# A change to a kernel

A Trainium2 kernel in raw Bass. Each change is traced through the code before it is run; then its result is given, and at the end why.

## The kernel

This version passes the check below. Parts that the changes do not touch are left out, as marked.

~~~python
from contextlib import ExitStack, contextmanager
import concourse.bass as bass
from concourse import mybir
F32 = mybir.dt.float32
BF16 = mybir.dt.bfloat16
U32 = mybir.dt.uint32
I32 = mybir.dt.int32
ACT = mybir.ActivationFunctionType
ALU = mybir.AluOpType
AX = mybir.AxisListType
P = 128
D = 256
DC = D // P
S = 1024
TS = S // P
DIN = 512
FC = DIN // P
E0 = 8
# ... lines 19 to 27 left out
QC = 512
NQC = S // QC
KQ = QC // P
GT = 4
GTOK = GT * P
# ... lines 33 to 43 left out
def at(buf, k):
    if isinstance(k, int):
        return buf[:, k]
    return buf[:, bass.ds(k, 1)].squeeze(1)
def row_bcast(ap, n, shape):
    return ap.unsqueeze(1).to_broadcast(shape)
# ... lines 50 to 52 left out
    def sb(self, name, shape, dt=F32):
        return self.ctx.enter_context(self.nc.sbuf_tensor(self.prefix + name, shape, dt))
    def ps(self, name, shape, dt=F32):
        return self.ctx.enter_context(self.nc.psum_tensor(self.prefix + name, shape, dt))
    def sem(self, name):
        self.sems.append(self.nc.alloc_semaphore(self.prefix + name))
        return self.sems[-1]
    def free_sems(self):
        self.nc.all_engine_barrier()
        self.nc.clear_and_free_semaphores(self.sems)
        self.nc.all_engine_barrier()
@contextmanager
def only_if(eng, flag):
    if flag is None:
        yield
    else:
        value = eng.value_load(flag, min_val=0, max_val=1)
        with eng.If(value == 1):
            yield
        with eng.Else():
            eng.nop()
        eng.nop()
def norm_stats(dve, rows, stats, moments):
    for t in range(GT):
        dve.bn_stats(stats[:, t, :], rows(t))
    dve.drain()
    for t in range(GT):
        last = dve.bn_aggr(moments[:, t, :], stats[:, t, :])
    return last
def norm_rstd(pool, moments, var_eps, rstd, eps, minus_half):
    pool.tensor_tensor(var_eps, moments[:, :, 1], eps, ALU.add)
    pool.drain()
    return pool.tensor_tensor(rstd, var_eps, minus_half, ALU.pow)
def norm_apply(dve, out, rows, moments, rstd):
    for t in range(GT):
        last = dve.tensor_scalar(out[:, t, :], rows(t), moments[:, t, 0:1], rstd[:, t:t + 1], ALU.subtract, ALU.mult)
    return last
def token_pass(nc, io, const, stage, mix, src, fallback, dst):
    n_groups = io["tokens"] // GTOK
    pre = f"t{stage}_"
# ... lines 93 to 103 stand in the diff
        best_at = m.sb("best_at", [P, GT, 8], U32)
        chosen0, chosen1 = m.sb("chosen0", [P, GT, E0]), m.sb("chosen1", [P, GT, E0])
        tally = m.sb("tally", [P, GT, E0])
        tally_p = m.sb("tally_p", [P, E0])
        any_keep = m.sb("any_keep", [P, 1])
# ... lines 109 to 144 stand in the diff
            return v[g] if isinstance(g, int) else v[bass.ds(g, 1)].squeeze(0)
        ctx.callback(m.free_sems)
        block = ctx.enter_context(nc.Block())
        @block.sync
        def _(sp):
            def load_from(v):
                def load(g):
                    sp.dma_start(at(x, g % 4), dram_at(v, g)).then_inc(loaded, 16)
# ... lines 153 to 174 stand in the diff
                    sp.dma_start(buf[:], io[name].rearrange("(c p) e -> p c e", p=P)).then_inc(weights, 16)
                for buf, name in ((b_in, "b_in"), (b_g, "b_g"), (b_sp, "b_sp"), (b_out, "b_out"),
                                  (norm_w, "norm_w"), (norm_b, "norm_b")):
                    sp.dma_start(buf[:], io[name]).then_inc(weights, 16)
            if fallback is None:
                run(load_from(src_g))
            else:
                kept = sp.value_load(const["flag"][0:1, stage - 1:stage], min_val=0, max_val=1)
                with sp.If(kept == 1):
                    run(load_from(fb_g))
                with sp.Else():
                    run(load_from(src_g))
                sp.nop()
            if mix:
                sp.wait_ge(stored, 16 * n_groups)
        n_weights = 16 * (10 if mix else 1)
        @block.tensor
        def _(pe):
            pe.wait_ge(weights, n_weights)
            if mix:
                for c in range(DC):
                    for j in range(FC):
                        last = pe.matmul(psG[c][:], w_inT[:, j, c * P:(c + 1) * P], w_g[:, j, :],
                                         start=(j == 0), stop=(j == FC - 1))
                for f in range(FC):
                    for j in range(FC):
                        last = pe.matmul(ps_log[:, f:f + 1], w_g[:, j, f * P:(f + 1) * P], b_in[:, j:j + 1],
# ... lines 202 to 218 stand in the diff
                pe.wait_ge(group_done, g + 1)
                pe.sem_inc(log_waited, 1)
                for t in range(GT):
                    last = pe.transpose(ps_log[:, t * E0:(t + 1) * E0], logT[:, t * P:(t + 1) * P],
                                        const["ident"][0:E0, 0:E0])
                last.then_inc(log_ready, 1)
            def mix_gate(g):
                pe.wait_ge(xnT_ready, (g + 1) * DC)
                for f in range(FC):
                    pe.wait_ge(gate_silu, g * FC + f + 1)
                    for c in range(DC):
                        last = pe.matmul(psG[f % 2][:], w_ig[:, c, f * P:(f + 1) * P], xnT[:, c, :],
                                         start=(c == 0), stop=(c == DC - 1))
                    last.then_inc(gate_ready, 1)
            def mix_out(g):
                for t in range(GT):
                    if t == 0:
                        pe.wait_ge(gate_silu, (g + 1) * FC + 2)
                    if t % 2 == 0:
                        pe.wait_ge(r_ready, g * 2 + t // 2 + 1)
                    for f in range(FC):
                        last = pe.matmul(psY[t // 2][:, t % 2, :], silu[:, f, t * P:(t + 1) * P], w_so[:, f, :],
                                         start=(f == 0), stop=(f == FC - 1))
                    if t % 2:
# ... lines 243 to 263 stand in the diff
            pe.matmul(ps_logT[:, 0:E0], const["ones"][:], tally_p[:], start=True, stop=True).then_inc(summed, 1)
        @block.scalar
        def _(act):
            if mix:
                act.wait_ge(folded_pe, 1)
                for c in range(DC):
                    act.activation(w_ig[:, c, :], psG[c][:], ACT.Copy).then_inc(folded, 1)
            def copy_turned(g, done_sem, out, out_ready):
                for c in range(DC):
                    act.wait_ge(done_sem, g * DC + c + 1)
                    act.activation(out[:, c, :], psT[c][:], ACT.Copy).then_inc(out_ready, 1)
            def copy_logT(g):
                act.wait_ge(logT_ready, g + 1)
                act.activation(logT[:], ps_logT[0:E0, :], ACT.Copy).then_inc(logT_copied, 1)
            def silus(g):
                for f in range(FC):
                    act.wait_ge(gate_ready, g * FC + f + 1)
# ... lines 281 to 287 stand in the diff
                act.wait_ge(folded, 4)
                copy_turned(0, turned, xnT, xnT_ready)
                silus(0)
# ... lines 291 to 299 stand in the diff
            def rstd_of(g, ready, mom, ve, rs, done_sem):
                pool.wait_ge(ready, g + 1)
                norm_rstd(pool, mom, ve[:], rs[:], const["eps"][:], const["minus_half"][:]).then_inc(done_sem, 1)
            def shifted(g):
                pool.wait_ge(xn_ready, g + 1)
# ... lines 305 to 328 stand in the diff
                dve.wait_ge(folded_pe, 1)
                dve.tensor_tensor(b_ig[:], ps_log[:, 0:FC], b_g[:], ALU.add).then_inc(folded, 1)
                dve.sem_inc(r_ready, 2)
            dve.memset(tally[:], 0.0)
            dve.sem_inc(group_done, 1)
            def normalise(g):
                dve.wait_ge(loaded, g * 16 + 16)
                rows = lambda t: at(x, g % 4)[:, t, :]
                norm_stats(dve, rows, stats, moments).then_inc(moments_ready, 1)
                dve.wait_ge(rstd_ready, g + 1)
                if not isinstance(g, int) or g > 0:
                    dve.wait_ge(turned, g * DC)
                    if mix:
                        dve.wait_ge(shifted_ready, g)
                norm_apply(dve, xn, rows, moments, rstd).then_inc(xn_ready, 1)
            def mix_sums(g):
                dve.wait_ge(shifted_ready, g + 1)
                for u in range(GT // 2):
                    dve.wait_ge(mixed, g * 2 + u + 1)
                    dve.tensor_tensor(r[:, 2 * u:2 * u + 2, :], psY[u][:], at(xn_b, g % 2)[:, 2 * u:2 * u + 2, :],
                                      ALU.add).then_inc(r_ready, 1)
                dve.drain()
                norm_stats(dve, lambda t: r[:, t, :], stats2, moments2).then_inc(moments2_ready, 1)
                dve.wait_ge(rstd2_ready, g + 1)
                for t in range(GT):
                    dve.tensor_scalar(r[:, t, :], r[:, t, :], moments2[:, t, 0:1], rstd2[:, t:t + 1],
                                      ALU.subtract, ALU.mult)
                dve.drain()
# ... lines 357 to 367 stand in the diff
                dve.drain()
                for t in range(GT):
                    dve.max(best[:, t, :], logits[:, t, :])
                dve.drain()
                for t in range(GT):
                    dve.max_index(best_at[:, t, :], best[:, t, :], logits[:, t, :])
                dve.drain()
                for k, chosen in ((0, chosen0), (1, chosen1)):
                    dve.tensor_tensor(chosen[:], const["iota0"][:], best_at[:, :, k:k + 1].to_broadcast([P, GT, E0]),
                                      ALU.is_equal)
                dve.drain()
                dve.tensor_tensor(tally[:], tally[:], chosen0[:], ALU.add)
# ... lines 380 to 397 stand in the diff
            dve.wait_ge(summed, 1)
            keep = const["keep"][:, stage, :]
            dve.tensor_scalar(keep, ps_logT[:, 0:E0], float(io["cap"]), None, ALU.is_le)
            dve.drain()
            dve.tensor_reduce(any_keep[:], keep, AX.X, ALU.max)
            dve.drain()
            dve.tensor_copy(const["flag"][:, stage:stage + 1], any_keep[:])
def moe_pass(nc, io, const, stage, src, dst):
    n_groups = io["tokens"] // GTOK
    with ExitStack() as ctx:
        m = Pools(nc, ctx, f"e{stage}_")
        x, xn, xnT = m.sb("x", [P, GT, D]), m.sb("xn", [P, GT, D]), m.sb("xnT", [P, DC, GTOK])
        stats, moments = m.sb("stats", [P, GT, 6]), m.sb("moments", [P, GT, 2])
        var_eps, rstd = m.sb("var_eps", [P, GT]), m.sb("rstd", [P, GT])
        gate = m.sb("gate", [P, DC, E0])
        w1, w2 = m.sb("w1", [P, E0, DC, D]), m.sb("w2", [P, E0, DC, D])
        b1, b2 = m.sb("b1", [P, E0, DC]), m.sb("b2", [P, E0, D])
        logits, share = m.sb("logits", [P, GT, E0]), m.sb("share", [P, GT, E0])
        best, best_at = m.sb("best", [P, GT, 8]), m.sb("best_at", [P, GT, 8], U32)
        chosen0, chosen1 = m.sb("chosen0", [P, GT, E0]), m.sb("chosen1", [P, GT, E0])
        total, inv_total = m.sb("total", [P, GT]), m.sb("inv_total", [P, GT])
        hidden, y = m.sb("hidden", [P, DC, GTOK]), m.sb("y", [P, 2, D])
        psT = [m.ps(f"psT{c}", [P, GTOK]) for c in range(DC)]
        psH = [m.ps(f"psH{c}", [P, GTOK]) for c in range(DC)]
        psY = [m.ps(f"psY{u}", [P, 2, D]) for u in range(2)]
        ps_log = m.ps("ps_log", [P, 512])
        weights, loaded, stored = m.sem("weights"), m.sem("loaded"), m.sem("stored")
        slot_waited = m.sem("slot_waited")
        moments_ready, rstd_ready, xn_ready = m.sem("moments_ready"), m.sem("rstd_ready"), m.sem("xn_ready")
        turned, xnT_ready, log_ready = m.sem("turned"), m.sem("xnT_ready"), m.sem("log_ready")
        gap_ready, exp_ready = m.sem("gap_ready"), m.sem("exp_ready")
        hidden_made, silu_made = m.sem("hidden_made"), m.sem("silu_made")
        y_made, y_taken, x_new = m.sem("y_made"), m.sem("y_taken"), m.sem("x_new")
        src_g, dst_g = (a.rearrange("(g t p) d -> g p t d", t=GT, p=P) for a in (src, dst))
        flag = const["flag"][0:1, stage:stage + 1]
        ctx.callback(m.free_sems)
        block = ctx.enter_context(nc.Block())
        @block.sync
        def _(sp):
            with only_if(sp, flag):
                sp.dma_start(gate[:], io["gate0T"].rearrange("(c p) e -> p c e", p=P)).then_inc(weights, 16)
                sp.dma_start(w1[:], io["w1T"].rearrange("e (c p) f -> p e c f", p=P)).then_inc(weights, 16)
                sp.dma_start(w2[:], io["w2T"].rearrange("e (c p) f -> p e c f", p=P)).then_inc(weights, 16)
                sp.dma_start(b1[:], io["b1"]).then_inc(weights, 16)
                sp.dma_start(b2[:], io["b2"]).then_inc(weights, 16)
                with sp.Fori(0, n_groups) as g:
                    sp.dma_start(x[:], src_g[bass.ds(g, 1)].squeeze(0)).then_inc(loaded, 16)
                    sp.wait_ge(x_new, g + 1)
                    sp.dma_start(dst_g[bass.ds(g, 1)].squeeze(0), x[:]).then_inc(stored, 16)
                    sp.wait_ge(stored, g * 16 + 16)
                    sp.sem_inc(slot_waited, 1)
        @block.tensor
        def _(pe):
            with only_if(pe, flag):
                pe.wait_ge(weights, 80)
                with pe.Fori(0, n_groups) as g:
                    pe.wait_ge(xn_ready, g + 1)
                    for c in range(DC):
                        for t in range(GT):
                            last = pe.transpose(psT[c][:, t * P:(t + 1) * P], xn[:, t, c * P:(c + 1) * P],
                                                const["ident"][:])
                        last.then_inc(turned, 1)
                    pe.wait_ge(xnT_ready, g * DC + DC)
                    for t in range(GT):
                        for c in range(DC):
                            last = pe.matmul(ps_log[:, t * E0:(t + 1) * E0], xnT[:, c, t * P:(t + 1) * P],
                                             gate[:, c, :], start=(c == 0), stop=(c == DC - 1))
                    last.then_inc(log_ready, 1)
                    for e in range(E0):
                        n = g * (E0 * 2) + e * 2
                        for f in range(DC):
                            pe.wait_ge(silu_made, n + f + 1)
                            for c in range(DC):
                                last = pe.matmul(psH[f][:], w1[:, e, c, f * P:(f + 1) * P], xnT[:, c, :],
# ... lines 472 to 483 left out
        def _(act):
            with only_if(act, flag):
                act.sem_inc(silu_made, 2)
                act.wait_ge(weights, 80)
                with act.Fori(0, n_groups) as g:
                    for c in range(DC):
                        act.wait_ge(turned, g * DC + c + 1)
                        act.activation(xnT[:, c, :], psT[c][:], ACT.Copy).then_inc(xnT_ready, 1)
                    act.wait_ge(gap_ready, g + 1)
                    act.activation(share[:], share[:], ACT.Exp).then_inc(exp_ready, 1)
                    for e in range(E0):
                        n = g * (E0 * 2) + e * 2
# ... lines 496 to 501 left out
        def _(pool):
            with only_if(pool, flag):
                with pool.Fori(0, n_groups) as g:
                    pool.wait_ge(moments_ready, g + 1)
                    norm_rstd(pool, moments, var_eps[:], rstd[:], const["eps"][:],
                              const["minus_half"][:]).then_inc(rstd_ready, 1)
        @block.vector
        def _(dve):
            with only_if(dve, flag):
                dve.sem_inc(y_taken, 2)
                dve.wait_ge(weights, 80)
                with dve.Fori(0, n_groups) as g:
                    rows = lambda t: x[:, t, :]
                    dve.wait_ge(loaded, g * 16 + 16)
                    norm_stats(dve, rows, stats, moments).then_inc(moments_ready, 1)
                    dve.wait_ge(rstd_ready, g + 1)
                    norm_apply(dve, xn, rows, moments, rstd).then_inc(xn_ready, 1)
                    dve.wait_ge(log_ready, g + 1)
                    dve.tensor_copy(logits[:], ps_log[:, 0:GT * E0])
# ... lines 521 to 526 left out
                    dve.tensor_tensor(share[:], logits[:], best[:, :, 0:1].to_broadcast([P, GT, E0]), ALU.subtract)\
                       .then_inc(gap_ready, 1)
                    dve.drain()
                    for k, chosen in ((0, chosen0), (1, chosen1)):
                        dve.tensor_tensor(chosen[:], const["iota0"][:],
                                          best_at[:, :, k:k + 1].to_broadcast([P, GT, E0]), ALU.is_equal)
                    dve.drain()
                    dve.tensor_tensor(chosen0[:], chosen0[:], chosen1[:], ALU.add)
                    dve.drain()
                    dve.tensor_tensor(chosen0[:], chosen0[:],
                                      row_bcast(const["keep"][:, stage, :], GT, [P, GT, E0]), ALU.mult)
                    dve.wait_ge(exp_ready, g + 1)
                    dve.tensor_reduce(total[:], share[:], AX.X, ALU.add)
                    dve.drain()
                    dve.tensor_tensor(share[:], share[:], chosen0[:], ALU.mult)
                    dve.reciprocal(inv_total[:], total[:])
                    dve.drain()
                    dve.tensor_scalar(inv_total[:], inv_total[:], 0.5, None, ALU.mult)
                    dve.drain()
                    dve.tensor_tensor(share[:], share[:], inv_total[:].unsqueeze(2).to_broadcast([P, GT, E0]),
                                      ALU.mult)
                    for e in range(E0):
                        for u in range(2):
                            dve.wait_ge(y_made, g * (E0 * 2) + e * 2 + u + 1)
                            dve.tensor_tensor(y[:], psY[u][:], row_bcast(b2[:, e, :], 2, [P, 2, D]), ALU.add)\
                               .then_inc(y_taken, 1)
                            dve.drain()
                            for t in range(2):
                                dve.tensor_scalar(y[:, t, :], y[:, t, :], share[:, 2 * u + t, e:e + 1], None, ALU.mult)
                            dve.drain()
                            last = dve.tensor_tensor(x[:, 2 * u:2 * u + 2, :], x[:, 2 * u:2 * u + 2, :], y[:], ALU.add)
                            if e == E0 - 1 and u == 1:
                                last.then_inc(x_new, 1)
# ... lines 560 to 562 left out
PREP = {
    2: [("stats", 0)], 3: [("stats", 1), ("norm", 0)], 4: [("turn", 0)], 5: [("turn", 1)], 6: [("norm", 1)],
    7: [("turn", 2), ("bias", 0)], 8: [("turn", 3)], 9: [("zg", 0)], 10: [("zg", 1)], 11: [("zg", 2)],
    12: [("zg", 3)], 13: [("route", 0)], 15: [("weigh", 0)], 17: [("zturn", 0)], 18: [("zturn", 1)],
    19: [("y", 0)], 20: [("y", 1)], 21: [("y", 2), ("stats", 2)], 22: [("y", 3), ("norm", 2)],
    23: [("turn", 4), ("stats", 3)], 24: [("turn", 5)], 25: [("norm", 3)], 26: [("turn", 6)], 27: [("turn", 7)],
# ... lines 569 to 574 left out
POST = {
    0: [("wo", 0)], 1: [("wo", 1)], 2: [("wo", 2), ("stats", 0)], 3: [("wo", 3)], 4: [("stats", 1), ("norm", 0)],
    6: [("turn", 0)], 7: [("turn", 1)], 8: [("norm", 1)], 9: [("turn", 2), ("bias", 0)], 10: [("turn", 3)],
    11: [("zg", 0)], 12: [("zg", 1)], 13: [("zg", 2)], 14: [("zg", 3)], 15: [("route", 0)], 17: [("weigh", 0)],
    19: [("zturn", 0)], 20: [("zturn", 1)], 21: [("y", 0)], 22: [("y", 1)], 23: [("y", 2)], 24: [("y", 3)],
    25: [("store", 0)],
}
BANKED = {"turn", "zg", "zturn", "y", "qk", "v", "wo", "denom"}
# ... lines 583 to 607 left out
def row_max_pass(nc, io, const):
    NB = io["tokens"] // S
    with ExitStack() as ctx:
# ... lines 611 to 616 left out
        turned = m.ps("turned", [P, QC])
        rows_loaded, part_stored, tabled = m.sem("rows_loaded"), m.sem("part_stored"), m.sem("tabled")
        scored, maxed, max_ready = m.sem("scored"), m.sem("maxed"), m.sem("max_ready")
        max_turned, part_ready, waited = m.sem("max_turned"), m.sem("part_ready"), m.sem("waited")
        parts_r = io["parts"].rearrange("b a c e (i g j) t -> b g a (c e i) (j t)", g=NHG, j=HG)
        shift_w = io["shift"].rearrange("b c (g j) (u p) -> b g (j u) c p", j=HG, p=P)
        flag = const["flag"][0:1, 2:3]
# ... lines 624 to 627 left out
        def _(sp):
            with only_if(sp, flag):
                with sp.Fori(0, NB) as b:
                    for hg in range(NHG):
                        src = parts_r[bass.ds(b, 1)].squeeze(0)[hg]
                        for a, buf in ((0, q_rows), (1, k_rows)):
                            for slot, c, n in RUNS[a]:
                                sp.dma_start(buf[slot * HD:(slot + n) * HD].rearrange("r h t -> r (h t)"),
# ... lines 636 to 641 left out
                        sp.sem_inc(waited, 1)
        @block.gpsimd
        def _(pool):
            with only_if(pool, flag):
# ... lines 646 to 653 left out
                pool.sem_inc(tabled, 1)
        @block.tensor
        def _(pe):
            with only_if(pe, flag):
                pe.wait_ge(tabled, 1)
                with pe.Fori(0, NB) as b:
                    for hg in range(NHG):
# ... lines 661 to 674 left out
                        pe.transpose(turned[0:NSC, 0:P], row_max[:], const["ident"][:]).then_inc(max_turned, 1)
        @block.vector
        def _(dve):
            with only_if(dve, flag):
                with dve.Fori(0, NB) as b:
                    for hg in range(NHG):
# ... lines 681 to 687 left out
                        dve.sem_inc(max_ready, 1)
                        dve.wait_ge(max_turned, b * NHG + hg + 1)
                        dve.tensor_scalar(row_maxT[:], turned[0:NSC, 0:P], -1.0, None, ALU.mult)
# ... lines 691 to 693 left out
                        dve.tensor_tensor(rest[:], row_maxT[:], part[:, 0, :], ALU.subtract)
# ... lines 695 to 697 left out
                        dve.tensor_tensor(part[:, 2, :], rest[:], part[:, 1, :], ALU.subtract).then_inc(part_ready, 1)
def sequence_pass(nc, io, const, shifted):
    NB = io["tokens"] // S
    n_rows = ROWS + (3 if shifted else 0)
    per_rows = 16 * (8 if shifted else 7)
    flag = const["flag"][0:1, 2:3] if shifted else None
    with ExitStack() as ctx:
        m = Pools(nc, ctx, "r_" if shifted else "s_")
        x = m.sb("x", [P, 3, TS, D])
        w_ag, w_base, w_b = m.sb("w_ag", [P, DC, NZG]), m.sb("w_base", [P, DC, D]), m.sb("w_b", [P, D])
        half_b = m.sb("half_b", [P, D])
        w_qk = m.sb("w_qk", [P, 2, DC, D])
        w_v, w_o = m.sb("w_v", [P, DC, D]), m.sb("w_o", [P, NHG, D])
# ... lines 711 to 726 left out
        class Side:
            def __init__(self, name, norms):
                self.norms = norms
                self.xn, self.xnT = m.sb(name + "xn", [P, GT, D]), m.sb(name + "xnT", [P, DC, S])
                self.stats = [m.sb(f"{name}stats{g}", [P, GT, 6]) for g in range(2)]
                self.moments = [m.sb(f"{name}moments{g}", [P, GT, 2]) for g in range(2)]
                self.var_eps, self.rstd = m.sb(name + "var_eps", [P, 2, GT]), m.sb(name + "rstd", [P, 2, GT])
# ... lines 734 to 739 left out
                self.moments_ready, self.rstd_ready = m.sem(name + "moments_ready"), m.sem(name + "rstd_ready")
                self.xn_ready = m.sem(name + "xn_ready")
# ... lines 742 to 744 left out
        weights, tabled, halved = m.sem("weights"), m.sem("tabled"), m.sem("halved")
# ... lines 746 to 758 left out
        x_out = io["out"].rearrange("(b t p) d -> b p t d", t=TS, p=P)
        parts_w = io["parts"].rearrange("b a c e r t -> b a c r e t")
        parts_r = io["parts"].rearrange("b a c e (i h) t -> b a (c e i) (h t)", h=H)
        def dram_at(vw, b):
            return vw[b] if isinstance(b, int) else vw[bass.ds(b, 1)].squeeze(0)
# ... lines 764 to 777 left out
        def _(sp):
            with only_if(sp, flag):
                bank_b = Uses()
                sp.sem_inc(x_stored, 16)
                for buf, name in ((w_ag, "w_agT"), (w_base, "w_baseT"), (w_v, "w_vT")):
                    sp.dma_start(buf[:], io[name].rearrange("(c p) e -> p c e", p=P)).then_inc(weights, 16)
                sp.dma_start(w_qk[:, 0], io["w_qT"].rearrange("(c p) e -> p c e", p=P)).then_inc(weights, 16)
                sp.dma_start(w_qk[:, 1], io["w_kT"].rearrange("(c p) e -> p c e", p=P)).then_inc(weights, 16)
                for buf, name in ((w_b, "w_b"), (half_b, "base_b"), (cos, "cos"), (sin, "sin")):
                    sp.dma_start(buf[:], io[name]).then_inc(weights, 16)
                sp.wait_ge(tabled, 1)
                for hg in range(NHG):
                    for j in range(HG):
                        h = hg * HG + j
                        sp.dma_start(w_o[32 * j:32 * j + HD, hg, :],
                                     io["w_oT"][h * HD:(h + 1) * HD, :]).then_inc(weights, 16)
                def rows(b, hg):
# ... lines 795 to 798 left out
                    for a, buf in ((0, q_rows), (1, k_rows)):
                        for slot, c, n in RUNS[a]:
                            sp.dma_start(buf[slot * HD:(slot + n) * HD, k, :, :].rearrange("r h t -> r (h t)"),
                                         dram_at(parts_r, b)[a, c * HD:(c + n) * HD, span]).then_inc(rows_loaded[k], 16)
# ... lines 803 to 805 left out
                def store_part(b, j, c):
                    a, g = j % 2, j // 2
                    sp.wait_ge(part_ready[c], b * 4 + j + 1)
                    sp.dma_start(dram_at(parts_w, b)[a, c, :, :, g * QC:(g + 1) * QC], part[c][:]).then_inc(part_stored[c], 16)
                def iteration(b, p, q):
                    for s in range(STEPS + 1):
                        if s == 0 and p is not None:
                            if not isinstance(p, int) or p >= 3:
                                sp.wait_ge(x_stored, (p - 1) * 16)
                            sp.dma_start(at(x, p % 3), dram_at(x_in, p)).then_inc(x_loaded, 16)
# ... lines 816 to 829 left out
                        if q is not None:
                            for kind, _ in POST.get(s, ()):
                                if kind in BANKED:
                                    bank_b.next()
                                if kind == "store":
                                    sp.wait_ge(post.free, bank_b.so_far() + 1)
                                    sp.dma_start(dram_at(x_out, q), at(x, q % 3)).then_inc(x_stored, 16)
# ... lines 837 to 843 left out
        def _(pe):
            with only_if(pe, flag):
# ... lines 846 to 849 left out
                def side_item(side, uses, kind, k, b):
                    if kind in BANKED:
                        fill(side, uses)
                    if kind == "turn":
                        g, c = k // 2, k % 2
                        pe.wait_ge(side.xn_ready, b * side.norms + g + 1)
# ... lines 856 to 955 left out
                pe.wait_ge(weights, 16 * (9 + H))
# ... lines 957 to 960 left out
                pe.sem_inc(used, 2)
# ... lines 962 to 972 left out
        def _(act):
            with only_if(act, flag):
# ... lines 975 to 1023 left out
                for p in range(2):
                    act.sem_inc(exped[p], 1)
                sequences(act, iteration, bank_a, bank_b)
        @block.gpsimd
        def _(pool):
            with only_if(pool, flag):
                bank_a, bank_b = Uses(), Uses()
                def side_item(side, uses, kind, k, b):
                    if kind in BANKED:
                        uses.next()
                    if kind == "stats":
                        pool.wait_ge(side.moments_ready, b * side.norms + k + 1)
                        norm_rstd(pool, side.moments[k % 2], side.var_eps[:, k % 2], side.rstd[:, k % 2],
                                  const["eps"][:], const["minus_half"][:]).then_inc(side.rstd_ready, 1)
                    if kind == "bias":
                        pool.wait_ge(side.xn_ready, b * side.norms + 2)
                        pool.tensor_tensor(at(x, b % 3), at(x, b % 3), row_bcast(half_b[:], TS, [P, TS, D]),
                                           ALU.add).then_inc(side.biased, 1)
                    if kind == "high":
# ... lines 1043 to 1046 left out
                        pool.tensor_tensor(turned_qk[:, 1, :], rope[:, 1, :], rope[:, 3, :], ALU.add).then_inc(rotated, 1)
                    if kind == "mid":
# ... lines 1049 to 1051 left out
                        pool.tensor_tensor(rest[:], turned_qk[:], part[0][:], ALU.subtract).then_inc(rest_ready, 1)
                    if kind == "low":
# ... lines 1054 to 1056 left out
                        pool.tensor_tensor(part[2][:], rest[:], part[1][:], ALU.subtract).then_inc(part_ready[2], 1)
                def iteration(b, p, q):
                    for s in range(STEPS + 1):
# ... lines 1060 to 1065 left out
                        if b is not None and s in DENOM_AT:
# ... lines 1067 to 1069 left out
                            pool.tensor_tensor(seen[:, 1, :], seen[:, 1, :], recip[:], ALU.add).then_inc(checked, 1)
# ... lines 1071 to 1087 left out
                pool.sem_inc(tabled, 1)
                sequences(pool, iteration, bank_a, bank_b)
                pool.drain()
                pool.sem_inc(seen_ready, 1)
        @block.vector
        def _(dve):
            with only_if(dve, flag):
                bank_a, bank_b = Uses(), Uses()
                def side_item(side, uses, kind, k, b):
                    n = uses.next() if kind in BANKED else None
                    xb = at(x, b % 3)
                    if kind == "stats":
# ... lines 1100 to 1103 left out
                        rows = lambda t: at(x, b % 3)[:, GT * g + t, :]
                        norm_stats(dve, rows, side.stats[g], side.moments[g]).then_inc(side.moments_ready, 1)
                    if kind == "norm":
                        g = k % 2
                        dve.wait_ge(side.rstd_ready, b * side.norms + k + 1)
# ... lines 1109 to 1111 left out
                        rows = lambda t: at(x, b % 3)[:, GT * g + t, :]
                        norm_apply(dve, side.xn, rows, side.moments[g], side.rstd[:, g]).then_inc(side.xn_ready, 1)
# ... lines 1114 to 1154 left out
                    if kind in ("y", "wo"):
# ... lines 1156 to 1158 left out
                        tiles = xb[:, 2 * k:2 * k + 2, :]
# ... lines 1160 to 1205 left out
                dve.wait_ge(weights, 16 * (9 + H))
# ... lines 1207 to 1210 left out
                dve.sem_inc(halved, 1)
                dve.sem_inc(prep.free, 1)
                dve.sem_inc(post.free, 1)
                dve.sem_inc(copied, 2)
# ... lines 1215 to 1231 left out
def build(nc, io):
    with ExitStack() as nc_ctx:
        m = Pools(nc, nc_ctx, "c_")
        const = {
# ... lines 1236 to 1260 left out
def _layouts(inp):
    import numpy as np
    c = np.ascontiguousarray
    def rows(a):
# ... lines 1265 to 1288 left out
def kernel(**inputs):
# ... lines 1290 to 1297 left out
    io = {name: nc.dram_tensor(name, a.shape, mybir.dt.from_np(a.dtype), kind="ExternalInput").ap()
# ... lines 1299 to 1301 left out
    for name in ("x_moe", "x_mix"):
        io[name] = nc.dram_tensor(name, (tokens, D), F32).ap()
    io["parts"] = nc.dram_tensor("parts", (shape[0], 2, 3, 2, P, S), BF16).ap()
    io["shift"] = nc.dram_tensor("shift", (shape[0], 3, H, S), BF16).ap()
    io["out"] = nc.dram_tensor("out", (tokens, D), F32, kind="ExternalOutput").ap()
# ... lines 1307 to 1309 left out
~~~

## The check

Each version is built for the chip and then run in the instruction-level simulator with its race detector on. The run must end, and the outputs must be finite and agree with the reference within bounds. A version can fail by a data race, a semaphore race, a deadlock, NaN or inf, wrong values, a read of memory that it has not written, or a refusal by the build. The simulator fills memory that was never written with NaN and refuses most reads of bytes that still belong to an earlier tile.

## Change 1, to the kernel above

~~~diff
--- before.py
+++ after.py
@@ -93,11 +93,8 @@
     with ExitStack() as ctx:
         m = Pools(nc, ctx, pre)
         x = m.sb("x", [P, 4, GT, D])
-        xn = m.sb("xn", [P, GT, D])
-        xnT = m.sb("xnT", [P, DC, GTOK])
-        stats, moments = m.sb("stats", [P, GT, 6]), m.sb("moments", [P, GT, 2])
-        var_eps, rstd = m.sb("var_eps", [P, GT]), m.sb("rstd", [P, GT])
-        gate = m.sb("gate", [P, DC, E0])
+        xT = m.sb("xT", [P, DC, GTOK])
+        gate, gate_sum = m.sb("gate", [P, DC, E0]), m.sb("gate_sum", [P, E0])
         logT = m.sb("logT", [E0, GTOK])
         logits = m.sb("logits", [P, GT, E0])
         best = m.sb("best", [P, GT, 8])
@@ -109,36 +106,34 @@
         psT = [m.ps(f"psT{c}", [P, GTOK]) for c in range(DC)]
         ps_logT = m.ps("ps_logT", [P, GTOK])
         ps_log = m.ps("ps_log", [P, 512])
-        loaded, weights = m.sem("loaded"), m.sem("weights")
-        moments_ready, rstd_ready = m.sem("moments_ready"), m.sem("rstd_ready")
-        xn_ready, turned, xnT_ready = m.sem("xn_ready"), m.sem("turned"), m.sem("xnT_ready")
+        loaded, weights, centred = m.sem("loaded"), m.sem("weights"), m.sem("centred")
+        gate_summed, x_turned, xT_ready = m.sem("gate_summed"), m.sem("x_turned"), m.sem("xT_ready")
         logT_ready, logT_copied = m.sem("logT_ready"), m.sem("logT_copied")
         log_ready, group_done, log_waited = m.sem("log_ready"), m.sem("group_done"), m.sem("log_waited")
-        tally_ready, summed, flagged = m.sem("tally_ready"), m.sem("summed"), m.sem("flagged")
+        x_waited = m.sem("x_waited")
+        tally_ready, summed, waited = m.sem("tally_ready"), m.sem("summed"), m.sem("waited")
         if mix:
             w_inT, w_g = m.sb("w_inT", [P, FC, D]), m.sb("w_g", [P, FC, DIN])
             b_in, b_g, b_sp = m.sb("b_in", [P, FC]), m.sb("b_g", [P, FC]), m.sb("b_sp", [P, FC])
             w_out = m.sb("w_out", [P, FC, D])
             b_out, norm_w, norm_b = m.sb("b_out", [P, D]), m.sb("norm_w", [P, D]), m.sb("norm_b", [P, D])
             w_ig, b_ig, w_so = m.sb("w_ig", [P, DC, DIN]), m.sb("b_ig", [P, FC]), m.sb("w_so", [P, FC, D])
+            xn, xnT = m.sb("xn", [P, GT, D]), m.sb("xnT", [P, DC, GTOK])
             xn_b, x_b = m.sb("xn_b", [P, 2, GT, D]), m.sb("x_b", [P, 2, GT, D])
-            silu = m.sb("silu", [P, FC, GTOK])
-            r = m.sb("r", [P, GT, D])
-            xn3, xn3T = m.sb("xn3", [P, GT, D]), m.sb("xn3T", [P, DC, GTOK])
+            silu, r = m.sb("silu", [P, FC, GTOK]), m.sb("r", [P, GT, D])
+            stats, moments = m.sb("stats", [P, GT, 6]), m.sb("moments", [P, GT, 2])
             stats2, moments2 = m.sb("stats2", [P, GT, 6]), m.sb("moments2", [P, GT, 2])
-            stats3, moments3 = m.sb("stats3", [P, GT, 6]), m.sb("moments3", [P, GT, 2])
+            var_eps, rstd = m.sb("var_eps", [P, GT]), m.sb("rstd", [P, GT])
             var_eps2, rstd2 = m.sb("var_eps2", [P, GT]), m.sb("rstd2", [P, GT])
-            var_eps3, rstd3 = m.sb("var_eps3", [P, GT]), m.sb("rstd3", [P, GT])
             psG = [m.ps(f"psG{k}", [P, GTOK]) for k in range(2)]
             psY = [m.ps(f"psY{k}", [P, 2, D]) for k in range(2)]
             folded_pe, folded = m.sem("folded_pe"), m.sem("folded")
+            moments_ready, rstd_ready, xn_ready = m.sem("moments_ready"), m.sem("rstd_ready"), m.sem("xn_ready")
+            turned, xnT_ready = m.sem("turned"), m.sem("xnT_ready")
             shifted_ready, gate_ready, gate_silu = m.sem("shifted_ready"), m.sem("gate_ready"), m.sem("gate_silu")
             mixed, r_ready, x_new = m.sem("mixed"), m.sem("r_ready"), m.sem("x_new")
             moments2_ready, rstd2_ready = m.sem("moments2_ready"), m.sem("rstd2_ready")
-            moments3_ready, rstd3_ready = m.sem("moments3_ready"), m.sem("rstd3_ready")
-            xn3_ready, turned3, xn3T_ready = m.sem("xn3_ready"), m.sem("turned3"), m.sem("xn3T_ready")
             stored, slot_waited = m.sem("stored"), m.sem("slot_waited")
-        rT, rT_ready = (xn3T, xn3T_ready) if mix else (xnT, xnT_ready)
         src_g, dst_g, fb_g = (None if a is None else a.rearrange("(g t p) d -> g p t d", t=GT, p=P)
                               for a in (src, dst, fallback))
         def dram_at(v, g):
@@ -153,22 +148,30 @@
                 return load
             def run(load):
                 def slot_done(g):
+                    sp.wait_ge(x_turned, (g + 1) * DC)
+                    sp.sem_inc(waited, 1)
+                    if mix:
+                        sp.wait_ge(stored, g * 16 + 16)
+                        sp.sem_inc(slot_waited, 1)
+                def store(g):
                     if mix:
                         sp.wait_ge(x_new, g + 1)
                         sp.dma_start(dram_at(dst_g, g), at(x, g % 4)).then_inc(stored, 16)
-                        sp.wait_ge(stored, g * 16 + 16)
-                        sp.sem_inc(slot_waited, 1)
-                    else:
-                        sp.wait_ge(xn_ready, g + 1)
-                load(0)
-                sp.wait_ge(loaded, 16)
-                load(1)
-                with sp.Fori(0, n_groups - 2) as g:
-                    slot_done(g)
-                    sp.wait_ge(loaded, g * 16 + 32)
-                    load(g + 2)
-                slot_done(n_groups - 2)
-                slot_done(n_groups - 1)
+                for g in range(3):
+                    if g:
+                        sp.wait_ge(loaded, g * 16)
+                    load(g)
+                store(0)
+                sp.wait_ge(loaded, 48)
+                load(3)
+                with sp.Fori(1, n_groups - 3) as g:
+                    slot_done(g - 1)
+                    store(g)
+                    sp.wait_ge(loaded, g * 16 + 48)
+                    load(g + 3)
+                for g in range(n_groups - 3, n_groups):
+                    slot_done(g - 1)
+                    store(g)
             sp.dma_start(gate[:], io["gate0T"].rearrange("(c p) e -> p c e", p=P)).then_inc(weights, 16)
             if mix:
                 for buf, name in ((w_inT, "w_inT"), (w_g, "w_g"), (w_out, "w_out")):
@@ -202,17 +205,30 @@
                                          start=(j == 0), stop=(j == FC - 1))
                 last.then_inc(folded_pe, 1)
                 pe.wait_ge(folded, 4)
-            def turn(src_tile, g, ready, done_sem):
-                pe.wait_ge(ready, g + 1)
+            for c in range(DC):
+                last = pe.matmul(ps_logT[:, 0:E0], const["ones"][:], gate[:, c, :], start=(c == 0), stop=(c == DC - 1))
+            last.then_inc(gate_summed, 1)
+            pe.wait_ge(centred, 1)
+            def turn(tiles, done_sem):
                 for c in range(DC):
                     for t in range(GT):
-                        last = pe.transpose(psT[c][:, t * P:(t + 1) * P], src_tile[:, t, c * P:(c + 1) * P],
+                        last = pe.transpose(psT[c][:, t * P:(t + 1) * P], tiles[:, t, c * P:(c + 1) * P],
                                             const["ident"][:])
                     last.then_inc(done_sem, 1)
+            def turn_x(g):
+                if mix:
+                    pe.wait_ge(x_new, g + 1)
+                else:
+                    pe.wait_ge(loaded, g * 16 + 16)
+                    pe.sem_inc(x_waited, 1)
+                turn(at(x, g % 4), x_turned)
+            def turn_xn(g):
+                pe.wait_ge(xn_ready, g + 1)
+                turn(xn, turned)
             def log_parts(g):
-                pe.wait_ge(rT_ready, (g + 1) * DC)
+                pe.wait_ge(xT_ready, (g + 1) * DC)
                 for c in range(DC):
-                    last = pe.matmul(ps_logT[0:E0, :], gate[:, c, :], rT[:, c, :], start=(c == 0), stop=(c == DC - 1))
+                    last = pe.matmul(ps_logT[0:E0, :], gate[:, c, :], xT[:, c, :], start=(c == 0), stop=(c == DC - 1))
                 last.then_inc(logT_ready, 1)
             def log_turn(g):
                 pe.wait_ge(logT_copied, g + 1)
@@ -243,21 +259,21 @@
                         last.then_inc(mixed, 1)
             if not mix:
                 with pe.Fori(0, n_groups) as g:
-                    turn(xn, g, xn_ready, turned)
+                    turn_x(g)
                     log_parts(g)
                     log_turn(g)
             else:
-                turn(xn, 0, xn_ready, turned)
+                turn_xn(0)
                 mix_gate(0)
                 mix_out(0)
                 with pe.Fori(1, n_groups) as g:
-                    turn(xn, g, xn_ready, turned)
+                    turn_xn(g)
                     mix_gate(g)
                     mix_out(g)
-                    turn(xn3, g - 1, xn3_ready, turned3)
+                    turn_x(g - 1)
                     log_parts(g - 1)
                     log_turn(g - 1)
-                turn(xn3, n_groups - 1, xn3_ready, turned3)
+                turn_x(n_groups - 1)
                 log_parts(n_groups - 1)
                 log_turn(n_groups - 1)
             pe.wait_ge(tally_ready, 1)
@@ -281,7 +297,7 @@
                     act.activation(silu[:, f, :], psG[f % 2][:], ACT.Silu, bias=b_ig[:, f:f + 1]).then_inc(gate_silu, 1)
             if not mix:
                 with act.Fori(0, n_groups) as g:
-                    copy_turned(g, turned, xnT, xnT_ready)
+                    copy_turned(g, x_turned, xT, xT_ready)
                     copy_logT(g)
             else:
                 act.sem_inc(gate_silu, 2)
@@ -291,9 +307,9 @@
                 with act.Fori(1, n_groups) as g:
                     copy_turned(g, turned, xnT, xnT_ready)
                     silus(g)
-                    copy_turned(g - 1, turned3, xn3T, xn3T_ready)
+                    copy_turned(g - 1, x_turned, xT, xT_ready)
                     copy_logT(g - 1)
-                copy_turned(n_groups - 1, turned3, xn3T, xn3T_ready)
+                copy_turned(n_groups - 1, x_turned, xT, xT_ready)
                 copy_logT(n_groups - 1)
         @block.gpsimd
         def _(pool):
@@ -305,24 +321,29 @@
                 pool.tensor_tensor(at(xn_b, g % 2), xn[:], row_bcast(b_out[:], GT, [P, GT, D]), ALU.add)
                 pool.tensor_tensor(at(x_b, g % 2), at(x, g % 4), row_bcast(norm_b[:], GT, [P, GT, D]),
                                    ALU.add).then_inc(shifted_ready, 1)
-            if not mix:
-                with pool.Fori(0, n_groups) as g:
-                    rstd_of(g, moments_ready, moments, var_eps, rstd, rstd_ready)
-            else:
-                pool.wait_ge(weights, n_weights)
-                rstd_of(0, moments_ready, moments, var_eps, rstd, rstd_ready)
-                shifted(0)
-                with pool.Fori(1, n_groups) as g:
+            if mix:
+                def prepare(g):
                     rstd_of(g, moments_ready, moments, var_eps, rstd, rstd_ready)
                     shifted(g)
-                    rstd_of(g - 1, moments2_ready, moments2, var_eps2, rstd2, rstd2_ready)
-                    rstd_of(g - 1, moments3_ready, moments3, var_eps3, rstd3, rstd3_ready)
-                rstd_of(n_groups - 1, moments2_ready, moments2, var_eps2, rstd2, rstd2_ready)
-                rstd_of(n_groups - 1, moments3_ready, moments3, var_eps3, rstd3, rstd3_ready)
+                def second(g):
+                    rstd_of(g, moments2_ready, moments2, var_eps2, rstd2, rstd2_ready)
+                pool.wait_ge(weights, n_weights)
+                prepare(0)
+                prepare(1)
+                with pool.Fori(1, n_groups - 1) as g:
+                    second(g - 1)
+                    prepare(g + 1)
+                second(n_groups - 2)
+                second(n_groups - 1)
         @block.vector
         def _(dve):
+            dve.wait_ge(weights, n_weights)
+            dve.wait_ge(gate_summed, 1)
+            dve.tensor_scalar(gate_sum[:], ps_logT[:, 0:E0], 1.0 / D, None, ALU.mult)
+            dve.drain()
+            dve.tensor_tensor(gate[:], gate[:], row_bcast(gate_sum[:], DC, [P, DC, E0]), ALU.subtract)\
+               .then_inc(centred, 1)
             if mix:
-                dve.wait_ge(weights, n_weights)
                 for f in range(FC):
                     last = dve.tensor_scalar(w_so[:, f, :], w_out[:, f, :], b_sp[:, f:f + 1], None, ALU.mult)
                 last.then_inc(folded, 1)
@@ -357,11 +378,6 @@
                 dve.tensor_tensor(r[:], r[:], row_bcast(norm_w[:], GT, [P, GT, D]), ALU.mult)
                 dve.drain()
                 dve.tensor_tensor(at(x, g % 4), r[:], at(x_b, g % 2), ALU.add).then_inc(x_new, 1)
-                dve.drain()
-                rows = lambda t: at(x, g % 4)[:, t, :]
-                norm_stats(dve, rows, stats3, moments3).then_inc(moments3_ready, 1)
-                dve.wait_ge(rstd3_ready, g + 1)
-                norm_apply(dve, xn3, rows, moments3, rstd3).then_inc(xn3_ready, 1)
             def route(g):
                 dve.wait_ge(log_ready, g + 1)
                 dve.tensor_copy(logits[:], ps_log[:, 0:GT * E0]).then_inc(group_done, 1)
@@ -380,18 +396,21 @@
                 dve.drain()
                 dve.tensor_tensor(tally[:], tally[:], chosen1[:], ALU.add)
             if not mix:
-                normalise(0)
-                with dve.Fori(1, n_groups) as g:
-                    normalise(g)
-                    route(g - 1)
-                route(n_groups - 1)
+                with dve.Fori(0, n_groups) as g:
+                    route(g)
             else:
                 normalise(0)
-                with dve.Fori(1, n_groups) as g:
-                    normalise(g)
+                normalise(1)
+                mix_sums(0)
+                normalise(2)
+                with dve.Fori(2, n_groups - 1) as g:
                     mix_sums(g - 1)
-                    route(g - 1)
+                    normalise(g + 1)
+                    route(g - 2)
+                mix_sums(n_groups - 2)
+                route(n_groups - 3)
                 mix_sums(n_groups - 1)
+                route(n_groups - 2)
                 route(n_groups - 1)
             dve.drain()
             dve.tensor_reduce(tally_p[:], tally[:].rearrange("p t e -> p e t"), AX.X, ALU.add).then_inc(tally_ready, 1)
~~~

### Trace

1. Hunks in order.
- SBUF: `xT`, `gate_sum` new; the `xn3` family removed; `xn`, `xnT`, `stats` move under `mix`.
- Semaphores: `centred`, `gate_summed`, `x_turned`, `xT_ready`, `x_waited`, `waited` new; `flagged` removed.
- SP: loads run three groups ahead in `x[g % 4]`; `store` split from `slot_done`.
- PE: column sum of `gate` into `ps_logT[:, 0:E0]`; `turn_x` transposes raw `x` into `psT`; `log_parts` reads `xT`.
- PE and ACT loops: `turned3` and `xn3T` replaced by `x_turned` and `xT`.
- Pool: idle without `mix`; `prepare` runs a group ahead.
- DVE: centres `gate`; third norm removed; loops reordered.

2. Values. `ones.T @ gate[:, c, :]` summed over c = 0, 1 puts the sum over 256 rows on every partition; times `1.0 / D` is the mean per expert. Then x · (g − mean g) = (x − mean x) · g. The old logit was that times `rstd`, a positive number per token. `route` uses the logits only through `max` and `max_index`, so the top two experts are unchanged apart from rounding at near ties.

3. Gate prologue. PE waits `weights`, increments `gate_summed` on the last matmul; DVE waits it, writes `gate_sum`, drains, rewrites `gate` and increments `centred`. PE's `pe.wait_ge(centred, 1)` precedes the first `log_parts`, covering both the new `gate` and the reuse of `ps_logT`. Operands: one PSUM input on DVE, output [128, 8] fp32. Deadlock with `folded`? DVE now blocks on `gate_summed` before its two `folded` increments, so the question is whether PE waits `folded` first. In the PE hunk `pe.wait_ge(folded, 4)` stands inside `if mix:` above the new matmul loop.

4. Following that with `mix` true. `folded` is incremented by ACT twice (`w_ig` copies, c = 0, 1), by DVE once on the last `w_so` product, and by DVE once on `b_ig`. Total 4, agreeing with the constant. After the change the DVE order is:
- `dve.wait_ge(weights, n_weights)`
- `dve.wait_ge(gate_summed, 1)`
- centring, `centred`
- `if mix:` `w_so`, `folded` + 1, `b_ig`, `folded` + 1.

The PE order is:
- fold matmuls, `last.then_inc(folded_pe, 1)`
- `pe.wait_ge(folded, 4)`
- gate-sum matmuls, `last.then_inc(gate_summed, 1)`.

ACT waits `folded_pe`, which arrives, and brings `folded` to 2. DVE stands at `gate_summed` = 0, and the only increment of `gate_summed` is on a matmul behind `pe.wait_ge(folded, 4)`. PE needs the two DVE increments, which are behind DVE's wait. No other printed line increments either semaphore; lines 202 to 218 and 305 to 328 are given by the diff, so the stretch is fully visible. ACT then stops at `act.wait_ge(folded, 4)`. This is a cycle on every schedule in a mix pass.

5. Without `mix` there is no `folded` wait; PE reaches the gate sum straight after `weights` = 16, so the cycle does not arise there. The body of `build` is left out, so the order of the passes is not printed; the `mix` branch, its weights and the DRAM tensor `x_mix` show that such a pass exists. Any fault in a plain pass that runs earlier would be met first, so that pass is traced next.

6. Plain pass, SP. `load(0)`; wait 16; `load(1)`; wait 32; `load(2)`; `store(0)` is empty; wait 48; `load(3)`. Slots 0 to 3 are fresh. Trip g = 1: `slot_done(0)` waits `x_turned` ≥ 2, then `loaded` ≥ 64, then `load(4)` into slot 0. The only reader of slot 0 is `turn_x(0)`, whose two increments are attached to transposes; the Trainium skill, TensorE: Matmul & The Clock Gate, states that matmuls finish in program order, so 2 covers all eight. Trip g = 2: `x_turned` ≥ 4, `loaded` ≥ 80, `load(5)` into slot 1. Last trip g = n − 4: `loaded` ≥ 16(n − 1), `load(n − 1)`. One load is in flight at a time, so each multiple of 16 names one group.

7. Semaphore race on `loaded`? PE waits `g * 16 + 16` while SP may already have pushed the count three groups beyond. The count only rises, and because of the serial loads the value 16(g + 1) is reached only by load g landing. The passing DVE wait had this form with two groups ahead. The tail `slot_done(n − 4)` to `slot_done(n − 2)` waits up to `x_turned` ≥ 2(n − 1), reached since PE makes 2n increments. `x_waited` and `waited` have no waiter and are cleared after the barrier in `free_sems`.

8. Plain pass, `psT` and `xT` reuse. The removed DVE wait `turned` ≥ g·DC guarded `xn`, which no longer exists here. `turn_x(g + 1)` overwrites `psT[c]`; ACT's copies of group g are done, because `log_parts(g)` earlier on PE waited `xT_ready` ≥ 2(g + 1). ACT's write of `xT` for g + 1 waits `x_turned` ≥ 2(g + 1) + c + 1, from transposes that complete after the `log_parts(g)` matmuls reading `xT`. Both directions are ordered.

9. Plain pass, logits. `log_parts(g + 1)` rewrites `ps_logT` after `log_turn(g)` waited `logT_copied` ≥ g + 1. `copy_logT(g + 1)` writes `logT` after `logT_ready`, which follows the transposes of g. `log_turn(g)` waits `group_done` ≥ g + 1: the seed of 1, then one per `route`. DVE trips 0, 1, ..., n − 1 each wait `log_ready` ≥ g + 1. Between consecutive `route` calls `normalise` is gone: `tally += chosen1` of trip g is followed by the copy, a `drain`, and only later by the rewrite of `chosen1` and `tally`. The `logits` rewrite follows three drains after `max_index`. For the first trip, `memset(tally)` is separated from its first read by the same drains. The plain pass shows no fault.

10. Mix pass beyond the prologue, briefly. `load(4)` at g = 1 follows `x_turned` ≥ 2 and `stored` ≥ 16, so slot 0 is free. `turn_xn(g)` reuses `psT` after `log_parts(g − 2)` waited `xT_ready`; `turn_x(g − 1)` follows `mix_gate(g)`'s `xnT_ready` wait. Pool's `shifted(g + 1)` writes `xn_b[(g + 1) % 2]` after `xn_ready` ≥ g + 2, and DVE issues `normalise(g + 1)` after `mix_sums(g − 1)`, the reader of that slot. None of this is reached, since PE never leaves the prologue. SBUF use shrinks and the PSUM set is unchanged at 8 banks.

11. Weighing. The plain pass closes on every checked access, its riskiest being `load(g + 3)` closed by `sp.wait_ge(x_turned, (g + 1) * DC)`. In the mix pass the cycle between `pe.wait_ge(folded, 4)` and `dve.wait_ge(gate_summed, 1)` holds on every schedule, before any group is processed, so no later race or value error can appear ahead of it. The forecast is a deadlock at the start of the mix token pass.

Verdict before the run: it deadlocks (chance of passing: 2 in 100).

### Result

The version was refused by the build.

~~~text
AssertionError: a register-held lhsT / LDWEIGHTS address is not supported with float32 operands
  line 194, in token_pass: @block.tensor
  line 262, in _: turn_x(g)
  line 224, in turn_x: turn(at(x, g % 4), x_turned)
  line 215, in turn: last = pe.transpose(psT[c][:, t * P:(t + 1) * P], tiles[:, t, c * P:(c + 1) * P],
~~~

## Trying a fix

The message refuses a float32 stationary operand whose address sits in a register. At line 262 `turn_x(g)` runs inside `with pe.Fori(0, n_groups) as g:`, so `at(x, g % 4)` takes the `bass.ds` branch and the transpose at line 215 receives a moving address. The change set this off by transposing `x` in place of the fixed tile `xn`; `turn_x(g - 1)` in the mix loop has the same slip. One repair is a slot known at build time. Unrolling PE's two token loops makes `g` an integer and needs no extra copy or tile; the other engines keep their loops. The cycle between `folded` and `gate_summed` that step 4 found is also real: here PE's `folded` wait is moved behind the gate-sum matmuls.

~~~diff
--- before.py
+++ after.py
@@ -205,8 +205,9 @@
                                          start=(j == 0), stop=(j == FC - 1))
                 last.then_inc(folded_pe, 1)
-                pe.wait_ge(folded, 4)
             for c in range(DC):
                 last = pe.matmul(ps_logT[:, 0:E0], const["ones"][:], gate[:, c, :], start=(c == 0), stop=(c == DC - 1))
             last.then_inc(gate_summed, 1)
+            if mix:
+                pe.wait_ge(folded, 4)
             pe.wait_ge(centred, 1)
             def turn(tiles, done_sem):
@@ -259,5 +260,5 @@
                         last.then_inc(mixed, 1)
             if not mix:
-                with pe.Fori(0, n_groups) as g:
+                for g in range(n_groups):
                     turn_x(g)
                     log_parts(g)
@@ -267,5 +268,5 @@
                 mix_gate(0)
                 mix_out(0)
-                with pe.Fori(1, n_groups) as g:
+                for g in range(1, n_groups):
                     turn_xn(g)
                     mix_gate(g)
~~~

Integer groups give every transpose a fixed address, while all waits keep their counts and order. Before its `folded` wait PE now issues the gate sum, which writes only `ps_logT` and reads `gate` and `ones`, so DVE can proceed to both of its `folded` increments. Remaining risks are the longer PE program, whose size depends on the unprinted token count, the reordered mix loops, and rounding at near ties. The counts of those loops close on paper, so a pass is likely. Chance of passing: 80 in 100.

The patched version passed the check.

The run confirms the build now accepts the kernel and it ends with correct values; it was not run on a chip. The patch cures the fault and keeps the change, giving up PE's rolled group loops, so its program grows with the group count. The mix-loop and `folded` hunks were not tested alone. The forecast's "all waits keep their counts and order" holds of the unrolling alone: the other hunk moves the `folded` wait behind the gate-sum matmuls.

## Why change 1 failed

The rule for the first fault comes from the message: TensorE's float32 lhsT address must be fixed when the kernel is built. In `pe.transpose` the data is that operand. In `token_pass` the earlier kernel transposed only `xn`, `xn3` and `logT`, whose addresses are static; `at(x, g % 4)` went only to DMA, DVE and Pool instructions.

The second fault, never reached by a run, rests on the waits: an engine must not wait for a count whose missing increments stand behind an increment that it issues later itself. Earlier, DVE made both its `folded` increments with no wait on work that PE issued behind `pe.wait_ge(folded, 4)`.

On a chip. The build refuses this version, so no program exists and nothing reaches a chip.

The trace in hindsight. No step tested the operand of the new transpose. Step 1 noted "`turn_x` transposes raw `x` into `psT`", and steps 6 and 8 checked only its ordering; the one operand check, in step 3, covered the gate sum alone. Step 9 closed with "The plain pass shows no fault", assuming a slot chosen by a loop register is as legal on TensorE as on DMA or DVE. The two branches of `at`, the `Fori` index and `dt=F32` were all printed.

The cycle of step 4 holds on reading, but the failing version was never run, and the patched version has both faults mended, so no run showed the deadlock. Step 11 ranked only run-time faults, and a build refusal precedes them all.

Step 7 overstates the earlier kernel's lead: without `mix`, `load(g + 2)` stood behind `sp.wait_ge(xn_ready, g + 1)`, so at DVE's wait for a group the count on `loaded` could be one group beyond it, not two.

To carry over. When a change points a TensorE transpose, or a matmul's lhsT, at a ring slot chosen inside a `Fori` loop, check whether the index is a Python int or a register: this build refuses a register-held lhsT address with float32 operands. Check this before ranking run-time faults, since a build refusal is met first.
